# A change to a kernel

A Trainium2 kernel in raw Bass. Each change is traced through the code before it is run; then its result is given, and at the end why.

## The inputs

From the reference program:

~~~python
kernel_name = 'mk_adaln_ffn_d1_seqx_r2_412dc3'
~~~

The reference program's inputs, by name, type and shape:

~~~text
x: float32 [32, 128, 512]
itok_B_0_63: int32 [32]
L0_cond_W: float32 [64, 512, 512]
L0_cond_b: float32 [64, 512]
L0_ffn_w_gate: float32 [1536, 512]
L0_ffn_w_up: float32 [1536, 512]
L0_ffn_w_down: float32 [512, 1536]
~~~

## The kernel

This version passes the check below. Parts that the changes do not touch are left out, as marked.

~~~python
from contextlib import ExitStack
import concourse.bass as bass
from concourse import mybir
B, S, H = 32, 128, 512
CATS = 64
INNER = 1536
BLOCK = 32
P = 128
CHUNK = 512
CHUNKS = B * S // CHUNK
BPC = CHUNK // S
KH = H // P
NT = INNER // P
ROW = NT * CHUNK
PIECE_TILES = 3
PIECE = PIECE_TILES * CHUNK
Q = NT // PIECE_TILES
PIECES = Q * CHUNKS
WCOLS = INNER * H // P
WBLOCKS = WCOLS // BLOCK
TILE_BLOCKS = 512 // BLOCK
SLICES = 3
WSLICES = WCOLS // 512
BANKS = 6
PASS1 = (6, 5, 6, 5, 6, 6, 0, 0)
LEAD = 8
RING = 4
SPILLED = 19
KEPT = PIECES - SPILLED
AHEAD = 6
PASS2 = {5: (0, 0, 3, 4), 6: (4, 4, 4, 4), 7: (4, 4, 1, 0)}
MSLOTS = 4
ACT_MAG = 3
TURNED = 7
LOCAL = 4
LOADED = PIECES - LOCAL
UP_SLOTS = (5, 0, 1, 2, 3, 4, 6, 5, 0, 1, 2, 3, 4, 6, 5, 0, 1, 2, 3, 4, 6, 5, 0, 1, 2, 6, 3, 4)
EVEN_AT, ODD_AT = 21, 22
WARM = 11
ACT_QMAX = 32767.0
W_QMAX = 7.0
TINY = 1e-12
ROUND = 1.5 * 2.0 ** 23
ROUND32 = ROUND * 32
RMAX = bass.bass_isa.ReduceOp.max
def adaln_ffn(nc, x, cats, cond_w, cond_b, w_gate, w_up, w_down, out):
    f32, f16, i16 = mybir.dt.float32, mybir.dt.float16, mybir.dt.int16
    i32, u16, bf16 = mybir.dt.int32, mybir.dt.uint16, mybir.dt.bfloat16
    ALU, ACT, AX = mybir.AluOpType, mybir.ActivationFunctionType, mybir.AxisListType
    gate_dram = nc.dram_tensor("gate_scratch", (PIECES, P, PIECE), f32, kind="Internal").ap()
    up_dram = nc.dram_tensor("up_scratch", (PIECES, P, PIECE), f32, kind="Internal").ap()
    prod_dram = nc.dram_tensor("product_scratch", (SPILLED, P, PIECE), f32, kind="Internal").ap()
    ctx = ExitStack()
    with ctx:
        arena = ctx.enter_context(nc.sbuf_tensor("arena", [P, 207 * 1024], mybir.dt.uint8))
        base = nc.sbuf_base - 207 * 1024
        def place(name, offset, shape, dt):
            return nc.alloc_sbuf_tensor_at(name, [P] + shape, dt, offset=base + offset)
        K = 1024
        wt_gate = place("wt_gate", 0, [2, KH, INNER], f16)
        prod_ring = place("prod_ring", 0, [RING, PIECE], f32)
        prod_kept = place("prod_kept", 24 * K, [KEPT - 2 * RING, PIECE], f32)
        cond_head = place("cond_head", 24 * K, [CHUNKS - 1, KH, CHUNK], f32)
        xq_head = place("xq_head", 24 * K, [CHUNKS - 1, KH, 2, CHUNK], f16)
        bias_rows = place("bias_rows", 80 * K, [H], f32)
        onehot = place("onehot", 82 * K, [B], f32)
        xcode = place("xcode", 84 * K, [KH * CHUNK], i16)
        wd_tile = place("wd_tile", 88 * K, [INNER], f32)
        ramp = place("ramp", 94 * K, [32], f32)
        ramp_turned = place("ramp_turned", 94 * K + 128, [32], f32)
        code = place("code", 80 * K, [2, PIECE], i16)
        sigq = place("sigq", 86 * K, [PIECE], u16)
        cmag = place("cmag", 89 * K, [2, PIECE], i16)
        act_codes = place("act_codes", 0, [PIECES, PIECE], i16)
        wt_up = place("wt_up", 96 * K, [2, KH, INNER], f16)
        wt_down = place("wt_down", 120 * K, [2, NT, H], f16)
        w_ring = place("w_ring", 96 * K, [BPC, KH, H], f32)
        x_ring = place("x_ring", 128 * K, [BPC, H], f32)
        xt = place("xt", 136 * K, [2, KH, S], f32)
        R = 144 * K
        wf = place("wf", R, [WSLICES, 512], f32)
# ... lines 82 to 101 left out
        C = R + 56 * K
# ... lines 103 to 106 left out
        bias = place("bias", C + 5376, [B, KH], f32)
# ... lines 108 to 114 left out
        NS = 48
# ... lines 116 to 118 left out
        def cond_chunk_at(i):
            last = isinstance(i, int) and i == CHUNKS - 1
            return cond_last[:, 0:1, :, :] if last else cond_head[:, bass.ds(i, 1), :, :]
        def xq_at(i, part):
            last = isinstance(i, int) and i == CHUNKS - 1
            return xq_last[:, 0:1, :, part, :] if last else xq_head[:, bass.ds(i, 1), :, part, :]
        def act_piece(n):
            return act_codes[:, bass.ds(n, 1), :].rearrange("p a n -> p (a n)")
        def gate_piece(j):
            return (j + LEAD) % PIECES
        def product_at(j):
            if j >= PIECES - RING:
                return gate_ring[:, j % RING, :]
            return prod_ring[:, j % RING, :] if j < SPILLED + RING else prod_kept[:, j - SPILLED - RING, :]
        def back_slot(k):
            return (k + RING) % AHEAD
        def up_place(p):
            slot = UP_SLOTS[p]
            return up_ring[:, slot, :] if slot < AHEAD else up_extra[:, slot - AHEAD, :]
        def up_before(p):
            return max((i for i in range(p) if UP_SLOTS[i] == UP_SLOTS[p]), default=None)
        def up_count(p):
            return 16 * UP_SLOTS[:p + 1].count(UP_SLOTS[p])
        def max_piece(k):
            return (k + 2) % PIECES
        def load_of(k):
            return k if k < LOADED - 2 else k - LOCAL
        def max_of(p):
            return p if p < LOADED - 2 else p + LOCAL
        def up_again(q):
            return up_place(LOADED - 2 + q % 2)
        def gate_again(q):
            return (gate_odd if q % 2 else gate_even)[:, :]
        def o_slot(h, q):
            if h == 0:
                return o_even[:, q, :, :, :]
            return o_odd_head[:, q, :, :, :] if q < Q // 2 else o_odd_tail[:, q - Q // 2, :, :, :]
        def stored(n, side):
            return 16 * (PIECES // 2 * side + Q // 2 * (n // Q) + n % Q // 2 + 1)
        def mag_by_act(j):
            return j % ACT_MAG == 0
        def mags_to(j):
            return sum(mag_by_act(i) == mag_by_act(j) for i in range(j + 1))
        def due(count, at, of):
            return -(-(at + 1) * count // of) + -at * count // of
        names = iter(range(NS))
        def scalar_column():
            n = next(names)
            return scal[:, n:n + 1]
        psum = [ctx.enter_context(nc.psum_tensor(f"bank{n}", [P, CHUNK], f32)) for n in range(6)]
        wt_bank = ctx.enter_context(nc.psum_tensor("wt_bank", [P, 2, KH, P], f16))
        bias_bank = ctx.enter_context(nc.psum_tensor("bias_bank", [P, 512], f32))
        def up_bank(i, n):
            if isinstance(i, int) and i == 2 * CHUNKS - 1 and n >= BANKS:
                return bias_bank[:, :] if n % 2 else wt_bank[:, :, :, :].rearrange("p h k n -> p (h k n)").bitcast(f32)
            return psum[n % BANKS][:, :]
        def down_bank(h, r):
            if h == 0:
                return psum[r][:, :]
            if r < 2:
                return psum[BPC + r][:, :]
            if r == 2:
                return wt_bank[:, :, :, :].rearrange("p h k n -> p (h k n)").bitcast(f32)
            return bias_bank[:, :]
        TURN_BANKS = (wt_bank, bias_bank, psum[5], psum[4], psum[3], psum[2])
        def turn_bank(n):
            bank = TURN_BANKS[n if n < len(TURN_BANKS) else n % 2]
            if bank is wt_bank:
                return wt_bank[:, :, :, :]
            return bank[:, :].bitcast(f16).rearrange("p (h k n) -> p h k n", h=2, k=KH)
        def sem(name):
            return ctx.enter_context(nc.semaphore(name))
        idx_in, bias_in, wgate_in, wup_in = sem("idx_in"), sem("bias_in"), sem("wgate_in"), sem("wup_in")
        w_in = [sem(f"w_in{n}") for n in range(BPC)]
        x_in = [sem(f"x_in{n}") for n in range(BPC)]
        ident_made, kx_made = sem("ident_made"), sem("kx_made")
        onehot_made, bias_summed, bias_ready = sem("onehot_made"), sem("bias_summed"), sem("bias_ready")
        x_turned, x_copied = sem("x_turned"), sem("x_copied")
        cond_done, cond_copied = sem("cond_done"), sem("cond_copied")
        last_half_done, last_half_copied = sem("last_half_done"), sem("last_half_copied")
        w_scaled, w_rounded, w_stepped = sem("w_scaled"), sem("w_rounded"), sem("w_stepped")
        w_high, w_low = sem("w_high"), sem("w_low")
        w_turned, w_copied = sem("w_turned"), sem("w_copied")
        wt_ready = [sem(f"wt_ready{n}") for n in range(SLICES)]
        wscale_ready = sem("wscale_ready")
# ... lines 204 to 245 left out
        R_X, R_GATE, R_ACT, R_UP, R_PROD = 1, 2, 3, 4, 5
# ... lines 247 to 251 left out
        def piece_rows(dram, n):
            return dram[bass.ds(n, 1), :, :].rearrange("a p n -> (a p) n")
        def held(eng, value):
            if not isinstance(value, int):
                eng.compute_val(value)
            return value
        block = ctx.enter_context(nc.Block())
        @block.sync
        def _(sp):
            def load_x_batch(i, r, first):
                b = BPC * i + r
                if not first:
                    turned = held(sp, b - BPC + 1)
                    sp.wait_ge(idx_in, 16)
                    sp.wait_ge(x_turned, turned)
                sp.dma_start(x_ring[:, r, :],
                             x_flat[bass.ds(b, 1), :, :].rearrange("a s d -> (a s) d")).then_inc(x_in[r], 16)
            def load_w_batch(i, r, first):
                b = BPC * i + r
                cat = sp.value_load(cat_id[0:1, bass.ds(b, 1)], min_val=0, max_val=CATS - 1)
                sp.wait_ge(idx_in, 16)
                if not first:
                    sp.wait_ge(cond_done, b - BPC + 1)
                sp.dma_start(w_ring[:, r, :, :],
                             cond_w[bass.ds(cat, 1), :, :].rearrange("a (p k) h -> p (a k) h", k=KH))\
                    .then_inc(w_in[r], 16)
            sp.dma_start(cat_id[0:1, :], cats.rearrange("(a n) -> a n", a=1)).then_inc(idx_in, 16)
            for r in range(2):
                load_x_batch(0, r, True)
            sp.wait_ge(idx_in, 16)
            for r in range(BPC):
                load_w_batch(0, r, True)
                if r < BPC - 2:
                    load_x_batch(0, r + 2, True)
            def load_chunk(i, gate_parts):
                for r in range(BPC):
                    load_x_batch(i, r, False)
                    load_w_batch(i, r, False)
                    if r in gate_parts:
                        at = SLICES * gate_parts[r]
                        sp.dma_start(wf[:, at:at + SLICES, :], wg_view[:, at:at + SLICES, :]).then_inc(wgate_in, 16)
            load_chunk(1, {3: 0})
            load_chunk(2, {0: 1, 1: 2, 3: 3})
# ... lines 295 to 306 left out
            def load_gate(j):
                n = gate_piece(j)
                sp.wait_ge(stage_out[n % Q % 2], stored(n, 0))
                sp.dma_start(gate_ring[:, j % RING, :], piece_rows(gate_dram, n)).then_inc(gate_in[j % RING], 16)
            def store_product(j):
                sp.wait_ge(product_made, j + 1)
                sp.dma_start(piece_rows(prod_dram, j), prod_ring[:, j % RING, :]).then_inc(product_out[j % RING], 16)
# ... lines 314 to 328 left out
            def load_up(p):
                n, before = max_piece(max_of(p)), up_before(p)
                if p < AHEAD:
                    sp.wait_ge(act_made, PIECES - AHEAD + p + 1)
                elif before is not None:
                    sp.wait_ge(umag_made, max_of(before) + 1)
                else:
                    sp.wait_ge(tile_done, 2 * NT * CHUNKS)
                sp.wait_ge(stage_out[n % Q % 2], stored(n, 1))
                sp.dma_start(up_place(p), piece_rows(up_dram, n)).then_inc(up_in[UP_SLOTS[p]], 16)
            def load_gate_again(n, q):
                sp.dma_start(gate_again(q), piece_rows(gate_dram, n)).then_inc(gate_again_in[q % 2], 16)
            def load_again(n, q):
                sp.dma_start(up_again(q), piece_rows(up_dram, n)).then_inc(up_again_in[q % 2], 16)
                load_gate_again(n, q)
            def load_x(b, r):
                sp.dma_start(x_res[:, r % 2, :], x_flat[bass.ds(b, 1), :, :].rearrange("a s d -> (a s) d"))\
                    .then_inc(xres_in[r % 2], 16)
# ... lines 347 to 366 left out
            for n in range(Q + 1, 2 * Q + 1):
                sp.wait_ge(ucode_made, n + 1)
                sp.wait_ge(sgn_made, n + 1)
                load_again(n + 2, n)
            def finish_chunk(i, pairs_left, last):
                for r in range(BPC):
                    if r < pairs_left:
# ... lines 374 to 393 left out
        def _(pool):
            def over_partitions(which):
                pool.wait_ge(part_max, which + 1)
                nc.gpsimd.partition_all_reduce(am[which], pm[which], P, RMAX).then_inc(all_max, 1)
            for which in range(PROD + 1):
                over_partitions(which)
        @block.scalar
        def _(act):
            act.dma_start(cat_row[0:CATS, :], cats.rearrange("(a n) -> a n", a=1).to_broadcast([CATS, B]))\
                .then_inc(bias_in, 16)
            act.dma_start(bias_rows[0:CATS, :], cond_b).then_inc(bias_in, 16)
            def copy_xt(i, r, first):
                b = BPC * i + r
                act.wait_ge(x_turned, b + 1)
                if not first or r >= 2:
                    act.wait_ge(cond_done, b - 1)
                nc.scalar.activation(xt[:, r % 2, :, :], psum[4 + r % 2][:, :].rearrange("p (k s) -> p k s", k=KH),
                                     ACT.Copy).then_inc(x_copied, 1)
            def high_part(w, n, slot, used):
                act.wait_ge(w_stepped, WSLICES * w + n + 1)
                if used:
                    act.wait_ge(wt_ready[slot], used)
                nc.scalar.activation(wparts[:, bass.ds(slot, 1), 0, :].rearrange("p a c -> p (a c)"),
                                     wf[:, bass.ds(n, 1), :].rearrange("p a c -> p (a c)"),
                                     ACT.Copy, scale=w_mul[w]).then_inc(w_high, 1)
            def copy_wt(n):
                act.wait_ge(w_turned, n + 1)
                nc.scalar.activation(wt_gate[:, :, :, n * P:(n + 1) * P], turn_bank(n), ACT.Copy).then_inc(w_copied, 1)
            def turn_wt(w, it, j):
                n = WSLICES * w + SLICES * it + j
                act.wait_ge(w_low, n + 1)
                for h in range(2):
                    if w == 1:
                        dst = wt_up[:, h, :, bass.ds((SLICES * it + j) * P, P)]
                    else:
                        dst = wt_down[:, h, 4 * j:4 * j + 4, bass.ds(it * P, P)]
                    act.dma_start(dst, wparts[:, j, h, :], transpose=True).then_inc(wt_ready[j], 16)
            def cond_chunk(i, first, weights=None):
                for r in range(BPC):
                    copy_xt(i, r, first)
                    if weights == 1 and r == 1:
                        act.wait_ge(wscale_ready, 1)
                    if weights is not None and r >= weights:
                        high_part(0, BPC * (i - 4) + r - 1, BPC * (i - 4) + r - 1, 0)
# ... lines 438 to 447 left out
            for n in range(2):
                copy_wt(n)
            act.wait_ge(kx_made, 1)
            for k in range(1, KH):
                nc.scalar.activation(xcode[:, k * CHUNK:(k + 1) * CHUNK], cond_head[:, 0, k, :], ACT.Copy, scale=k_x)\
# ... lines 453 to 455 left out
            def copy_tile(i, n, first, dram, side):
                q, t = n // PIECE_TILES, NT * i + n
                done = 16 * (Q // 2) * i + 16 * (q // 2)
                if n % PIECE_TILES == 0 and (not first or q >= 2):
                    act.wait_ge(stage_out[q % 2], done)
                    act.wait_ge(piece_maxed, Q * i + q - 1)
                act.wait_ge(tile_done, t + 1)
# ... lines 463 to 495 left out
            def gate_code(j):
                act.wait_ge(scale_ready, R_GATE)
                act.wait_ge(gate_in[j % RING], 16 * (j // RING) + 16)
                if j >= 2:
                    act.wait_ge(sig_made, j - 1)
                    act.wait_ge(mag_scalar if mag_by_act(j - 2) else mag_vector, mags_to(j - 2))
                nc.scalar.activation(code[:, j % 2, :], gate_ring[:, j % RING, :], ACT.Copy, scale=k_g)\
                    .then_inc(code_made, 1)
            def sigmoid(j):
                act.wait_ge(code_made, j + 1)
                if j >= 2:
                    act.wait_ge(sigq_made, j - 1)
                nc.scalar.activation(sig[:, j % 2, :], code[:, j % 2, :], ACT.Sigmoid, scale=s_g)\
                    .then_inc(sig_made, 1)
            def code_magnitude(j):
                act.wait_ge(code_made, j + 1)
                if j >= 2:
                    act.wait_ge(product_made, j - 1)
                nc.scalar.activation(cmag[:, j % 2, :], code[:, j % 2, :], ACT.Abs).then_inc(mag_scalar, 1)
# ... lines 515 to 548 left out
            HEAD, TAIL = slice(0, CHUNK), slice(CHUNK, PIECE)
            def first_up_codes(cols, signs, codes):
                nc.scalar.activation(sgn[:, 0, cols], gate_again(0)[:, cols], ACT.Sign).then_inc(signs, 1)
                nc.scalar.activation(ocode[:, 0, cols], up_again(0)[:, cols], ACT.Copy, scale=k_u).then_inc(codes, 1)
            def up_codes(i, first):
                for q in range(1 if first else 0, Q):
                    act.wait_ge(gate_again_in[q % 2], 32 * i + (16 if q < 2 else 32))
                    if not first or q >= 2:
                        act.wait_ge(signed_made, Q * i + q - 1)
                    nc.scalar.activation(sgn[:, q % 2, :], gate_again(q), ACT.Sign).then_inc(sgn_made, 1)
                    if not first or q >= 2:
                        act.wait_ge(up_again_in[q % 2], 32 * i + (0 if q < 2 else 16))
                    if not first or q >= 2:
                        act.wait_ge(o_ready, Q * i + q - 1)
                    nc.scalar.activation(ocode[:, q % 2, :], up_again(q), ACT.Copy, scale=k_u)\
                        .then_inc(ucode_made, 1)
# ... lines 565 to 571 left out
            for k in range(PIECES - 2, PIECES):
                up_magnitude(k)
            first_up_codes(TAIL, sgn_made, ucode_made)
            act.wait_ge(umag_made, PIECES)
            up_codes(0, True)
            with act.Fori(1, CHUNKS) as i:
                up_codes(i, False)
        @block.tensor
        def _(pe):
            pe.wait_ge(ident_made, 1)
            def turn_x(i, r, first):
                b = BPC * i + r
                pe.wait_ge(x_in[r], 16 * i + 16)
                if not first or r >= 2:
                    pe.wait_ge(x_copied, b - 1)
                by_part = x_ring[:, r, :].rearrange("s (p k) -> s k p", k=KH)
                for k in range(KH):
                    mm = nc.tensor.transpose(psum[4 + r % 2][:, k * S:(k + 1) * S], by_part[:, k, :], ident32[:, :])
                mm.then_inc(x_turned, 1)
            def cond_matmul(i, r, first, last=False):
                b = BPC * i + r
                pe.wait_ge(x_copied, b + 1)
                pe.wait_ge(w_in[r], 16 * i + 16)
                if not first:
                    pe.wait_ge(cond_copied, b - BPC + 1)
                if last:
                    pe.wait_ge(cond_copied, B - BPC + 1)
                for m in range(KH):
                    bank = psum[0] if last and m < KH // 2 else psum[r]
                    for k in range(KH):
                        mm = nc.tensor.matmul(bank[:, m * S:(m + 1) * S], w_ring[:, r, k, m * P:(m + 1) * P],
                                              xt[:, r % 2, k, :], start=(k == 0), stop=(k == KH - 1))
                    if last and m == KH // 2 - 1:
                        mm.then_inc(last_half_done, 1)
                mm.then_inc(cond_done, 1)
            def turn_w(n):
                pe.wait_ge(w_low, n + 1)
                if n >= len(TURN_BANKS):
                    pe.wait_ge(w_copied, n - 5 if n < len(TURN_BANKS) + 2 else n - 1)
                elif TURN_BANKS[n] is psum[3]:
                    pe.wait_ge(cond_copied, B)
                elif TURN_BANKS[n] is psum[2]:
                    pe.wait_ge(cond_copied, B - 1)
                elif TURN_BANKS[n] is psum[4] or TURN_BANKS[n] is psum[5]:
                    pe.wait_ge(x_copied, B)
                for h in range(2):
                    for k in range(KH):
                        mm = nc.tensor.transpose(turn_bank(n)[:, h, k, :], wparts[:, n, h, k * P:(k + 1) * P], ident16[:, :])
                mm.then_inc(w_turned, 1)
            def cond_chunk(i, first, last):
                for r in range(BPC):
                    if r < BPC - 1:
                        turn_x(i, r + 1, first)
                    elif not last:
                        turn_x(i + 1, 0, False)
                    cond_matmul(i, r, first, last and r == BPC - 1)
            turn_x(0, 0, True)
            pe.wait_ge(onehot_made, 1)
            for m in range(KH):
                mm = nc.tensor.matmul(bias_bank[:, m * B:(m + 1) * B], bias_rows[0:CATS, m * P:(m + 1) * P],
                                      onehot[0:CATS, :], start=True, stop=True)
            mm.then_inc(bias_summed, 1)
            cond_chunk(0, True, False)
            with pe.Fori(1, CHUNKS - 1) as i:
                cond_chunk(i, False, False)
            cond_chunk(CHUNKS - 1, False, True)
            def tile_matmul(i, c, n, wt, first):
                t = NT * i + n
                bank = up_bank(i, n)
                if isinstance(i, int) and i == 2 * CHUNKS - 1 and n >= BANKS:
                    if n >= BANKS + 2:
                        pe.wait_ge(tile_copied, t - 1)
                elif not first or n >= BANKS:
                    pe.wait_ge(tile_copied, t - BANKS + 1)
                for k in range(KH):
# ... lines 647 to 652 left out
                    mm = nc.tensor.matmul(bank, w_lo, x_hi, start=False, stop=(k == KH - 1))
                mm.then_inc(tile_done, 1)
            def gate_chunk(i):
                first = isinstance(i, int) and i == 0
                if not first:
                    pe.wait_ge(xq_ready, KH + i)
                for n in range(NT):
                    if first:
                        pe.wait_ge(w_copied, max(n + 1, len(TURN_BANKS) if n >= 2 else 0))
                    tile_matmul(i, i, n, wt_gate, first)
                    if first and n < WSLICES - TURNED:
                        turn_w(TURNED + n)
            pe.wait_ge(ident_made, 2)
            for n in range(TURNED):
                turn_w(n)
# ... lines 668 to 678 left out
            def down_tile(h, q, r, t):
                k, bank = PIECE_TILES * q + t, down_bank(h, r)
                o_hi, o_lo = (o_slot(h, q)[:, part, t, r * P:(r + 1) * P] for part in range(2))
                nc.tensor.matmul(bank, o_hi, wt_down[:, 0, k, :], start=(k == 0), stop=False)
                nc.tensor.matmul(bank, o_hi, wt_down[:, 1, k, :], start=False, stop=False)
                return nc.tensor.matmul(bank, o_lo, wt_down[:, 0, k, :], start=False, stop=(k == NT - 1))
            def first_piece():
                for t in range(PIECE_TILES):
                    if t < PIECE_TILES - 1:
                        pe.wait_ge(third_ready, t + 1)
                    else:
                        pe.wait_ge(o_ready, 1)
                    for r in range(BPC):
                        mm = down_tile(0, 0, r, t)
                mm.then_inc(piece_used, 1)
            def down_quarter(i, h, q, first):
                pe.wait_ge(o_ready, Q * i + q + 1)
                for r in range(BPC):
                    if q == 0 and not first:
                        pe.wait_ge(y_made, BPC * (i - 2) + r + 1)
                    for t in range(PIECE_TILES):
                        mm = down_tile(h, q, r, t)
                    if q == Q - 1:
                        mm.then_inc(out_done, 1)
                if q < Q - 1:
                    mm.then_inc(piece_used, 1)
            for j in range(SLICES):
                pe.wait_ge(wt_ready[j], 64 * KH)
# ... lines 707 to 719 left out
                        down_quarter(2 * pair + h, h, q, False)
        @block.vector
        def _(dve):
            steps = [0]
            def link(ins):
                steps[0] += 1
                ins.then_inc(scalar_step, 1)
                dve.wait_ge(scalar_step, steps[0])
            V = nc.vector
            link(V.memset(ramp[:, 0:1], 0.0))
            link(V.memset(ident32[:, :], 0.0))
            for n in (1, 2, 4, 8, 16):
                link(V.tensor_scalar(ramp[:, n:2 * n], ramp[:, 0:n], float(n), None, ALU.add))
            link(V.transpose(ramp_turned[:, :], ramp[:, :]))
            for g in range(P // 32):
                mine = slice(32 * g, 32 * g + 32)
                done = V.tensor_scalar(ident32[mine, mine], ramp[mine, :], ramp_turned[mine, 0:1], None, ALU.is_equal)
                if g < P // 32 - 1:
                    link(done)
            done.then_inc(ident_made, 1)
            dve.wait_ge(ident_made, 1)
            for g in range(CATS // 32):
                mine = slice(32 * g, 32 * g + 32)
                link(V.tensor_scalar(part_f[mine, :], ramp_turned[mine, 0:1], 32.0 * g, None, ALU.add))
            V.tensor_copy(ident16[:, :], ident32[:, :]).then_inc(ident_made, 1)
            dve.wait_ge(bias_in, 32)
            link(V.tensor_copy(cat_f[0:CATS, :], cat_row[0:CATS, :]))
            V.tensor_scalar(onehot[0:CATS, :], cat_f[0:CATS, :], part_f[0:CATS, 0:1], None,
                            ALU.is_equal).then_inc(onehot_made, 1)
            def weight_steps(w, which):
                link(V.tensor_scalar(wstep[:, w, :], wstep[:, w, :], 1.0 / W_QMAX, TINY, ALU.mult, ALU.max))
                link(V.reciprocal(wrecip[:, w, :], wstep[:, w, :]))
                V.tensor_reduce(pm[which], wstep[:, w, :], AX.X, ALU.max).then_inc(part_max, 1)
            def weight_scale(w, which):
                dve.wait_ge(all_max, which + 1)
                mul_i, div_i, e_i = (a.bitcast(i32) for a in (w_mul[w], w_div[w], tmp[1]))
                link(V.tensor_scalar(tmp[0], am[which], W_QMAX, None, ALU.mult))
                link(V.tensor_scalar(e_i, tmp[0].bitcast(i32), 23, None, ALU.logical_shift_right))
                link(V.tensor_scalar(tmp[2].bitcast(i32), e_i, -1.0, 268.0, ALU.mult, ALU.add))
                link(V.tensor_scalar(mul_i, tmp[2].bitcast(i32), 23, None, ALU.logical_shift_left))
                link(V.tensor_scalar(tmp[2].bitcast(i32), e_i, 14.0, None, ALU.subtract))
                steps[0] += 1
                V.tensor_scalar(div_i, tmp[2].bitcast(i32), 23, None, ALU.logical_shift_left).then_inc(scalar_step, 1)
                dve.wait_ge(scalar_step, steps[0])
                V.tensor_copy(tmp[0], am[which]).then_inc(wscale_ready, 1)
            def blocks(a, w, n):
                return a[:, w, bass.ds(n * TILE_BLOCKS, TILE_BLOCKS)].unsqueeze(2).to_broadcast([P, TILE_BLOCKS, BLOCK])
            def quantise_slice(w, n):
                count = WSLICES * w + n + 1
                flat = wf[:, bass.ds(n, 1), :].rearrange("p a c -> p (a c)")
                by_block = wf[:, bass.ds(n, 1), :].rearrange("p a (g e) -> p (a g) e", e=BLOCK)
                V.tensor_tensor(by_block, by_block, blocks(wrecip, w, n), ALU.mult).then_inc(w_scaled, 1)
                dve.wait_ge(w_scaled, count)
                V.tensor_scalar(flat, flat, ROUND, ROUND, ALU.add, ALU.subtract).then_inc(w_rounded, 1)
                dve.wait_ge(w_rounded, count)
                V.tensor_tensor(by_block, by_block, blocks(wstep, w, n), ALU.mult).then_inc(w_stepped, 1)
            def low_part(w, n, slot):
                dve.wait_ge(w_high, WSLICES * w + n + 1)
                dve.wait_ge(w_stepped, WSLICES * w + n + 1)
                high, low = (wparts[:, bass.ds(slot, 1), h, :].rearrange("p a c -> p (a c)") for h in range(2))
                V.scalar_tensor_tensor(out=low, in0=wf[:, bass.ds(n, 1), :].rearrange("p a c -> p (a c)"),
                                       scalar=w_mul[w], in1=high, op0=ALU.mult, op1=ALU.subtract).then_inc(w_low, 1)
            def add_bias(i, r):
                b = BPC * i + r
                dve.wait_ge(cond_done, b + 1)
                V.tensor_tensor(cond_chunk_at(i)[:, :, :, r * S:(r + 1) * S].rearrange("p a k s -> p (a k) s"),
                                psum[r][:, :].rearrange("p (k s) -> p k s", k=KH),
                                bias[:, bass.ds(b, 1), :].rearrange("p a k -> p (a k)").unsqueeze(2).to_broadcast([P, KH, S]),
                                ALU.add).then_inc(cond_copied, 1)
            def cond_chunk(i, weights=None, between=None):
                for r in range(BPC):
                    if weights is not None:
                        n = BPC * (i - 4) + r
                        quantise_slice(0, n)
                        if r >= weights:
                            low_part(0, n - 2, n - 2)
                    add_bias(i, r)
                    if between:
                        between(r)
                dve.wait_ge(cond_copied, BPC * i + BPC)
                V.tensor_reduce(cond_max[:, bass.ds(i, 1)],
                                cond_chunk_at(i).rearrange("p a k s -> p (a k s)"),
                                AX.X, ALU.max, apply_absolute_value=True)
            dve.wait_ge(bias_summed, 1)
            link(V.tensor_copy(bias[:, :, :], bias_bank[:, 0:KH * B].rearrange("p (k b) -> p b k", k=KH)))
            cond_chunk(0)
            def gate_blocks(m):
                dve.wait_ge(wgate_in, 16 * m + 16)
                part = WBLOCKS // KH
                V.tensor_reduce(wstep[:, 0, m * part:(m + 1) * part],
                                wf[:, SLICES * m:SLICES * (m + 1), :].rearrange("p n (g e) -> p (n g) e", e=BLOCK),
                                AX.X, ALU.max, apply_absolute_value=True).then_inc(wblocks_maxed, 1)
            def in_chunk_3(r):
                if r < 3:
                    gate_blocks(r + 1)
                if r == 2:
                    dve.wait_ge(wblocks_maxed, KH)
                    weight_steps(0, WG)
                if r == 3:
                    weight_scale(0, WG)
# ... lines 820 to 823 left out
            with dve.Fori(5, CHUNKS - 1) as i:
                cond_chunk(i, 0)
            def last_max(at, cols, ks=slice(0, KH)):
                link(V.tensor_reduce(cond_max[:, at:at + 1], cond_last[:, 0, ks, cols], AX.XY, ALU.max,
                                     apply_absolute_value=True))
            old = (BPC - 1) * S
            for r in range(BPC - 1):
                if r < 2:
                    low_part(0, WSLICES - 2 + r, WSLICES - 2 + r)
                add_bias(CHUNKS - 1, r)
            dve.wait_ge(cond_copied, B - 1)
            last_max(CHUNKS - 1, slice(0, old))
            for half in range(2):
# ... lines 837 to 839 left out
                else:
                    dve.wait_ge(cond_done, B)
                V.tensor_tensor(cond_last[:, 0, ks, old:CHUNK],
                                psum[half * (BPC - 1)][:, ks.start * S:ks.stop * S].rearrange("p (k s) -> p k s", s=S),
                                bias[:, B - 1, ks].unsqueeze(2).to_broadcast([P, KH // 2, S]),
                                ALU.add).then_inc(cond_copied if half else last_half_copied, 1)
                if half == 0:
                    dve.wait_ge(last_half_copied, 1)
                else:
                    dve.wait_ge(cond_copied, B)
                last_max(CHUNKS + half, slice(old, CHUNK), ks)
            V.tensor_reduce(pm[COND], cond_max[:, :], AX.X, ALU.max).then_inc(part_max, 1)
            dve.wait_ge(all_max, COND + 1)
            link(V.tensor_scalar(s_x, am[COND], 1.0 / ACT_QMAX, TINY, ALU.mult, ALU.max))
            V.reciprocal(k_x, s_x).then_inc(kx_made, 1)
            dve.wait_ge(kx_made, 1)
            def split_codes(i, k=None):
                ks = slice(0, KH) if k is None else slice(k, k + 1)
                code = xcode[:, ks.start * CHUNK:ks.stop * CHUNK].rearrange("p (k s) -> p k s", s=CHUNK)
                count = KH + i if k is None else k + 1
                high, low = (xq_at(i, h)[:, :, ks, :].rearrange("p a k s -> p (a k) s") for h in range(2))
                V.tensor_scalar(high, code, ROUND32, ROUND32, ALU.add, ALU.subtract).then_inc(xhigh_made, 1)
                dve.wait_ge(xhigh_made, count)
                V.tensor_tensor(low, code, high, ALU.subtract).then_inc(xq_ready, 1)
                dve.wait_ge(xq_ready, count)
            def x_codes(i):
                whole = cond_chunk_at(i).rearrange("p a k s -> p (a k s)")
                V.tensor_scalar(xcode[:, :], whole, k_x, None, ALU.mult).then_inc(xcode_made, 1)
                dve.wait_ge(xcode_made, i + 1)
                split_codes(i)
            def piece_max(i, q, side):
                dve.wait_ge(tile_copied, NT * (CHUNKS * side + i) + PIECE_TILES * (q + 1))
                V.tensor_reduce(tile_max[:, side, bass.ds(Q * i + q, 1)], stage[:, q % 2, :, :].rearrange("p t c -> p (t c)"),
                                AX.X, ALU.max, apply_absolute_value=True).then_inc(piece_maxed, 1)
            def last_piece_max(side):
                for n, (a, b) in enumerate(((0, PIECE_TILES - 1), (PIECE_TILES - 1, PIECE_TILES))):
                    if n and side:
                        dve.wait_ge(tile_done, 2 * NT * CHUNKS)
                        part = up_bank(2 * CHUNKS - 1, NT - 1)
                    else:
                        dve.wait_ge(tile_copied, NT * CHUNKS * (side + 1) - PIECE_TILES + b)
                        part = stage[:, 1, a:b, :].rearrange("p t c -> p (t c)")
                    V.tensor_reduce(tile_max[:, side, PIECES - 1 + n:PIECES + n], part,
                                    AX.X, ALU.max, apply_absolute_value=True)\
                        .then_inc(piece_maxed if n else part_maxed, 1)
            def down_blocks(i):
                dve.wait_ge(wdown_tile_in, 16 * i + 16)
                V.tensor_reduce(wstep[:, 2, bass.ds(i * (WBLOCKS // KH), WBLOCKS // KH)],
                                wd_tile[:, :].rearrange("p (g e) -> p g e", e=BLOCK),
                                AX.X, ALU.max, apply_absolute_value=True).then_inc(wdown_maxed, 1)
            def gate_chunk(i, w):
                it = i if w == 1 else i - 4
# ... lines 892 to 904 left out
            def late_chunk(i, w, which):
# ... lines 906 to 919 left out
                if w == 1:
                    down_blocks(i)
            V.tensor_scalar(xcode[:, 0:CHUNK], cond_head[:, 0, 0, :], k_x, None, ALU.mult).then_inc(xcode_made, 1)
            dve.wait_ge(xcode_made, 1)
            for k in range(KH):
# ... lines 925 to 944 left out
            def step_from_max(which, values, unit, step, factor, meanwhile=None):
                V.tensor_reduce(pm[which], values, AX.X, ALU.max).then_inc(part_max, 1)
                if meanwhile:
                    meanwhile()
                dve.wait_ge(all_max, which + 1)
                link(V.tensor_scalar(step, am[which], per_code, TINY, ALU.mult, ALU.max))
                link(V.reciprocal(tmp[1], step))
                V.tensor_scalar(factor, tmp[1], unit, None, ALU.mult).then_inc(scale_ready, 1)
# ... lines 953 to 961 left out
            def code_magnitude(j):
                dve.wait_ge(code_made, j + 1)
                if j >= 2:
                    dve.wait_ge(product_made, j - 1)
                V.tensor_scalar(cmag[:, j % 2, :], code[:, j % 2, :], -1.0, None, ALU.mult).then_inc(neg_made, 1)
                dve.wait_ge(neg_made, mags_to(j))
                V.tensor_tensor(cmag[:, j % 2, :], code[:, j % 2, :], cmag[:, j % 2, :], ALU.max).then_inc(mag_vector, 1)
# ... lines 969 to 1031 left out
            def product_max(k):
                dve.wait_ge(umag_made, k + 1)
                if k >= 2:
                    dve.wait_ge(max_used, k - 1)
                V.tensor_tensor_reduce(junk[:, k % 2, :], act_piece(max_piece(k)), umag[:, k % MSLOTS, :], 1.0, 0.0,
                                       ALU.mult, ALU.max, o_max[:, k:k + 1]).then_inc(max_used, 1)
# ... lines 1038 to 1042 left out
            def signed_up(i, q):
                dve.wait_ge(ucode_made, Q * i + q + 1)
                dve.wait_ge(sgn_made, Q * i + q + 1)
                V.tensor_tensor(ocode[:, q % 2, :], ocode[:, q % 2, :], sgn[:, q % 2, :], ALU.mult).then_inc(signed_made, 1)
            def signed_third(t):
                cols = slice(t * CHUNK, (t + 1) * CHUNK)
                if t < 2:
                    dve.wait_ge(ucode_made if t else head_codes, 1)
                    dve.wait_ge(sgn_made if t else head_signs, 1)
                V.tensor_tensor(ocode[:, 0, cols], ocode[:, 0, cols], sgn[:, 0, cols], ALU.mult)\
                    .then_inc(signed_made if t == PIECE_TILES - 1 else third_signed, 1)
            step_from_max(PROD, o_max[:, :], c_o, s_o, k_o, lambda: signed_third(0))
            dve.wait_ge(scale_ready, R_PROD)
            def first_codes():
                for t in range(PIECE_TILES):
                    cols, last = slice(t * CHUNK, (t + 1) * CHUNK), t == PIECE_TILES - 1
                    high, low = (o_slot(0, 0)[:, part, t, :] for part in range(2))
                    if t:
                        signed_third(t)
                    dve.wait_ge(signed_made if last else third_signed, 1 if last else t + 1)
                    V.scalar_tensor_tensor(out=ocode[:, 0, cols], in0=act_codes[:, 0, cols], scalar=k_o,
                                           in1=ocode[:, 0, cols], op0=ALU.mult, op1=ALU.mult)\
                        .then_inc(prod_used if last else third_coded, 1)
                    dve.wait_ge(prod_used if last else third_coded, 1 if last else t + 1)
                    V.tensor_scalar(high, ocode[:, 0, cols], ROUND32, ROUND32, ALU.add, ALU.subtract)\
                        .then_inc(ohigh_made if last else third_high, 1)
                    dve.wait_ge(ohigh_made if last else third_high, 1 if last else t + 1)
                    V.tensor_tensor(low, ocode[:, 0, cols], high, ALU.subtract)\
                        .then_inc(o_ready if last else third_ready, 1)
                signed_up(0, 1)
                V.tensor_scalar(k_y, s_o, w_div[2], None, ALU.mult).then_inc(ky_made, 1)
            def product_codes(i, q, h, first, last=False):
                n = Q * i + q
                high, low = (o_slot(h, q)[:, part, :, :].rearrange("p t c -> p (t c)") for part in range(2))
# ... lines 1077 to 1093 left out
            def finish_tile(i, r, h, first):
                dve.wait_ge(out_done, BPC * i + r + 1)
                dve.wait_ge(xres_in[r % 2], 32 * i + (16 if r < 2 else 32))
                if not first or r >= 2:
                    dve.wait_ge(y_out_done[r % 2], 32 * i + (0 if r < 2 else 16))
                V.scalar_tensor_tensor(out=y_out[:, r % 2, :], in0=down_bank(h, r), scalar=k_y, in1=x_res[:, r % 2, :],
                                       op0=ALU.mult, op1=ALU.add).then_inc(y_made, 1)
            for h in range(2):
                for q in range(Q):
# ... lines 1103 to 1108 left out
            dve.wait_ge(ky_made, 1)
            def down_pair(pair, first, last):
                for h in range(2):
                    i = 2 * pair + h
                    for q in range(Q):
                        product_codes(i, q, h, False, last and h == 1)
                        finish_tile(i - 2, q, h, first and h == 0)
# ... lines 1116 to 1122 left out
_INS = ['x', 'itok_B_0_63', 'L0_cond_W', 'L0_cond_b', 'L0_ffn_w_gate', 'L0_ffn_w_up', 'L0_ffn_w_down']
_OUTS = [((B, S, H), 'float32')]
def kernel(**inputs):
# ... lines 1126 to 1131 left out
    for name in _INS:
        a = _np.ascontiguousarray(inputs[name])
        arrays[f"in_{name}_dram"] = a
        args.append(nc.dram_tensor(f"in_{name}_dram", a.shape, _mybir.dt.from_np(a.dtype), kind="ExternalInput").ap())
    for i, (shape, dtype) in enumerate(_OUTS):
        dt = _mybir.dt.from_np(_np.dtype(dtype))
        args.append(nc.dram_tensor(f"out_{i}_dram", shape, dt, kind="ExternalOutput").ap())
# ... lines 1139 to 1143 left out
~~~

## The check

Each version is built for the chip and then run in the instruction-level simulator with its race detector on. The run must end, and the outputs must be finite and agree with the reference within bounds. A version can fail by a data race, a semaphore race, a deadlock, NaN or inf, wrong values, a read of memory that it has not written, or a refusal by the build. The simulator fills memory that was never written with NaN and refuses most reads of bytes that still belong to an earlier tile.

## Change 1, to the kernel above

~~~diff
--- before.py
+++ after.py
@@ -32,6 +32,7 @@
 MSLOTS = 4
 ACT_MAG = 3
 TURNED = 7
+HALVED = 2
 LOCAL = 4
 LOADED = PIECES - LOCAL
 UP_SLOTS = (5, 0, 1, 2, 3, 4, 6, 5, 0, 1, 2, 3, 4, 6, 5, 0, 1, 2, 3, 4, 6, 5, 0, 1, 2, 6, 3, 4)
@@ -68,6 +69,7 @@
         wd_tile = place("wd_tile", 88 * K, [INNER], f32)
         ramp = place("ramp", 94 * K, [32], f32)
         ramp_turned = place("ramp_turned", 94 * K + 128, [32], f32)
+        spare = place("spare", 95 * K, [CHUNK], f16)
         code = place("code", 80 * K, [2, PIECE], i16)
         sigq = place("sigq", 86 * K, [PIECE], u16)
         cmag = place("cmag", 89 * K, [2, PIECE], i16)
@@ -172,6 +174,9 @@
             if isinstance(i, int) and i == 2 * CHUNKS - 1 and n >= BANKS:
                 return bias_bank[:, :] if n % 2 else wt_bank[:, :, :, :].rearrange("p h k n -> p (h k n)").bitcast(f32)
             return psum[n % BANKS][:, :]
+        wt_bank32 = wt_bank[:, :, :, :].rearrange("p h k n -> p (h k n)").bitcast(f32)
+        def half_bank(r, m):
+            return ((psum[0], psum[2], psum[3], wt_bank32), (psum[1], bias_bank, psum[0], wt_bank32))[r][m]
         def down_bank(h, r):
             if h == 0:
                 return psum[r][:, :]
@@ -190,8 +195,10 @@
             return ctx.enter_context(nc.semaphore(name))
         idx_in, bias_in, wgate_in, wup_in = sem("idx_in"), sem("bias_in"), sem("wgate_in"), sem("wup_in")
         w_in = [sem(f"w_in{n}") for n in range(BPC)]
+        w_head_in = [sem(f"w_head_in{n}") for n in range(HALVED)]
+        halves_copied = sem("halves_copied")
         x_in = [sem(f"x_in{n}") for n in range(BPC)]
-        ident_made, kx_made = sem("ident_made"), sem("kx_made")
+        ident_made, kx_made, spare_made = sem("ident_made"), sem("kx_made"), sem("spare_made")
         onehot_made, bias_summed, bias_ready = sem("onehot_made"), sem("bias_summed"), sem("bias_ready")
         x_turned, x_copied = sem("x_turned"), sem("x_copied")
         cond_done, cond_copied = sem("cond_done"), sem("cond_copied")
@@ -272,17 +279,20 @@
                 sp.wait_ge(idx_in, 16)
                 if not first:
                     sp.wait_ge(cond_done, b - BPC + 1)
-                sp.dma_start(w_ring[:, r, :, :],
-                             cond_w[bass.ds(cat, 1), :, :].rearrange("a (p k) h -> p (a k) h", k=KH))\
-                    .then_inc(w_in[r], 16)
+                rows = cond_w[bass.ds(cat, 1), :, :].rearrange("a (p k) h -> p (a k) h", k=KH)
+                if first and r < HALVED:
+                    sp.dma_start(w_ring[:, r, 0:KH // 2, :], rows[:, 0:KH // 2, :]).then_inc(w_head_in[r], 16)
+                    sp.dma_start(w_ring[:, r, KH // 2:KH, :], rows[:, KH // 2:KH, :]).then_inc(w_in[r], 16)
+                else:
+                    sp.dma_start(w_ring[:, r, :, :], rows).then_inc(w_in[r], 16)
             sp.dma_start(cat_id[0:1, :], cats.rearrange("(a n) -> a n", a=1)).then_inc(idx_in, 16)
             for r in range(2):
                 load_x_batch(0, r, True)
             sp.wait_ge(idx_in, 16)
             for r in range(BPC):
                 load_w_batch(0, r, True)
-                if r < BPC - 2:
-                    load_x_batch(0, r + 2, True)
+                if 1 <= r < BPC - 1:
+                    load_x_batch(0, r + 1, True)
             def load_chunk(i, gate_parts):
                 for r in range(BPC):
                     load_x_batch(i, r, False)
@@ -578,6 +588,11 @@
                 up_codes(i, False)
         @block.tensor
         def _(pe):
+            def spare_matmuls(count):
+                for _ in range(count):
+                    nc.tensor.matmul(psum[1][:, :], spare[:, 0:P], spare[:, :], start=True, stop=True)
+            pe.wait_ge(spare_made, 1)
+            spare_matmuls(8)
             pe.wait_ge(ident_made, 1)
             def turn_x(i, r, first):
                 b = BPC * i + r
@@ -588,7 +603,7 @@
                 for k in range(KH):
                     mm = nc.tensor.transpose(psum[4 + r % 2][:, k * S:(k + 1) * S], by_part[:, k, :], ident32[:, :])
                 mm.then_inc(x_turned, 1)
-            def cond_matmul(i, r, first, last=False):
+            def cond_matmul(i, r, first, last=False, between=None):
                 b = BPC * i + r
                 pe.wait_ge(x_copied, b + 1)
                 pe.wait_ge(w_in[r], 16 * i + 16)
@@ -603,6 +618,23 @@
                                               xt[:, r % 2, k, :], start=(k == 0), stop=(k == KH - 1))
                     if last and m == KH // 2 - 1:
                         mm.then_inc(last_half_done, 1)
+                    if between and m == KH // 2 - 1:
+                        between()
+                mm.then_inc(cond_done, 1)
+            def cond_halves(r, between):
+                pe.wait_ge(x_copied, r + 1)
+                for ks in (range(KH // 2), range(KH // 2, KH)):
+                    if ks.start and between:
+                        between()
+                    pe.wait_ge(w_in[r] if ks.start else w_head_in[r], 16)
+                    for m in range(KH):
+                        if r and m == 1:
+                            pe.wait_ge(bias_ready, 1)
+                        if r and m == 2:
+                            pe.wait_ge(halves_copied, 1)
+                        for k in ks:
+                            mm = nc.tensor.matmul(half_bank(r, m)[:, m * S:(m + 1) * S], w_ring[:, r, k, m * P:(m + 1) * P],
+                                                  xt[:, r % 2, k, :], start=(k == 0), stop=(k == KH - 1))
                 mm.then_inc(cond_done, 1)
             def turn_w(n):
                 pe.wait_ge(w_low, n + 1)
@@ -618,6 +650,19 @@
                     for k in range(KH):
                         mm = nc.tensor.transpose(turn_bank(n)[:, h, k, :], wparts[:, n, h, k * P:(k + 1) * P], ident16[:, :])
                 mm.then_inc(w_turned, 1)
+            def sum_bias_and_turn():
+                pe.wait_ge(onehot_made, 1)
+                for m in range(KH):
+                    mm = nc.tensor.matmul(bias_bank[:, m * B:(m + 1) * B], bias_rows[0:CATS, m * P:(m + 1) * P],
+                                          onehot[0:CATS, :], start=True, stop=True)
+                mm.then_inc(bias_summed, 1)
+                turn_x(0, 1, True)
+            def first_cond_chunk():
+                cond_halves(0, sum_bias_and_turn)
+                cond_halves(1, lambda: turn_x(0, 2, True))
+                pe.wait_ge(cond_copied, 1)
+                cond_matmul(0, 2, True, False, lambda: turn_x(0, 3, True))
+                cond_matmul(0, 3, True, False, lambda: turn_x(1, 0, False))
             def cond_chunk(i, first, last):
                 for r in range(BPC):
                     if r < BPC - 1:
@@ -626,12 +671,9 @@
                         turn_x(i + 1, 0, False)
                     cond_matmul(i, r, first, last and r == BPC - 1)
             turn_x(0, 0, True)
-            pe.wait_ge(onehot_made, 1)
-            for m in range(KH):
-                mm = nc.tensor.matmul(bias_bank[:, m * B:(m + 1) * B], bias_rows[0:CATS, m * P:(m + 1) * P],
-                                      onehot[0:CATS, :], start=True, stop=True)
-            mm.then_inc(bias_summed, 1)
-            cond_chunk(0, True, False)
+            spare_matmuls(5)
+            first_cond_chunk()
+            pe.wait_ge(cond_copied, HALVED)
             with pe.Fori(1, CHUNKS - 1) as i:
                 cond_chunk(i, False, False)
             cond_chunk(CHUNKS - 1, False, True)
@@ -726,6 +768,7 @@
                 ins.then_inc(scalar_step, 1)
                 dve.wait_ge(scalar_step, steps[0])
             V = nc.vector
+            V.memset(spare[:, :], 0.0).then_inc(spare_made, 1)
             link(V.memset(ramp[:, 0:1], 0.0))
             link(V.memset(ident32[:, :], 0.0))
             for n in (1, 2, 4, 8, 16):
@@ -782,6 +825,14 @@
             def add_bias(i, r):
                 b = BPC * i + r
                 dve.wait_ge(cond_done, b + 1)
+                if isinstance(i, int) and b < HALVED:
+                    for m in (0, 3, 1, 2):
+                        done = V.tensor_scalar(cond_head[:, 0, m, r * S:(r + 1) * S], half_bank(r, m)[:, m * S:(m + 1) * S],
+                                               bias[:, b, m:m + 1], None, ALU.add)
+                        if m == 3:
+                            done.then_inc(halves_copied, 1)
+                    done.then_inc(cond_copied, 1)
+                    return
                 V.tensor_tensor(cond_chunk_at(i)[:, :, :, r * S:(r + 1) * S].rearrange("p a k s -> p (a k) s"),
                                 psum[r][:, :].rearrange("p (k s) -> p k s", k=KH),
                                 bias[:, bass.ds(b, 1), :].rearrange("p a k -> p (a k)").unsqueeze(2).to_broadcast([P, KH, S]),
@@ -801,7 +852,8 @@
                                 cond_chunk_at(i).rearrange("p a k s -> p (a k s)"),
                                 AX.X, ALU.max, apply_absolute_value=True)
             dve.wait_ge(bias_summed, 1)
-            link(V.tensor_copy(bias[:, :, :], bias_bank[:, 0:KH * B].rearrange("p (k b) -> p b k", k=KH)))
+            V.tensor_copy(bias[:, :, :], bias_bank[:, 0:KH * B].rearrange("p (k b) -> p b k", k=KH)).then_inc(bias_ready, 1)
+            dve.wait_ge(bias_ready, 1)
             cond_chunk(0)
             def gate_blocks(m):
                 dve.wait_ge(wgate_in, 16 * m + 16)
~~~

### Trace

1. Hunks in order.
- `HALVED = 2`.
- `spare`: SBUF at 95 K, 512 f16.
- `wt_bank32` and `half_bank(r, m)`: psum[0..3], `bias_bank`, `wt_bank`.
- New semaphores `w_head_in[0..1]`, `halves_copied`, `spare_made`.
- `load_w_batch`: batches 0 and 1 split into two DMAs; x loads 2 and 3 issued one trip later.
- PE: 8 spare matmuls, then 5 more, into psum[1].
- `cond_matmul` gains `between`; `cond_halves` is new.
- PE: `sum_bias_and_turn` and `first_cond_chunk` replace `cond_chunk(0, True, False)`; a `cond_copied >= 2` wait comes before the Fori.
- DVE: memset of `spare`; `add_bias` for b=0,1 becomes four `tensor_scalar`; the bias copy signals `bias_ready` instead of `link`.

2. Does `spare` overlap something live? It takes 1024 bytes, 95 K to 96 K. `ramp_turned` ends at 94 K + 256, `wd_tile` at 94 K, `cmag` at 89 K + 6 K = 95 K; `wt_up` and `w_ring` begin at 96 K. `act_codes` is 32 × 3 K from 0 and covers it, but is written only in the later act phase. The PE reads of `spare` precede `cond_done`, and DVE writes `act_codes` only after its `cond_done` waits, so that overwrite is ordered.

3. Is `spare` written before it is read? `V.memset(spare[:, :], 0.0).then_inc(spare_made, 1)` is DVE's first instruction, and PE waits `spare_made >= 1`. A 128-column f16 stationary and a 512-column moving operand give one 2 KiB bank of f32, which is legal. The later five also write psum[1]. Its next user is `half_bank(1, 0)` with start at k=0, on the same engine. Per the Trainium skill's tensor engine page, matmuls start and complete in program order, so that write lands afterwards.

4. Are the loads complete? The trips issue w0; w1, x2; w2, x3; w3, with x0 and x1 before. All eight are there. For b=0 the head (k=0,1) raises `w_head_in[0]` to 16 and the tail (k=2,3) raises `w_in[0]` to 16. `cond_halves` waits the head before k=0,1 and the tail before k=2,3, so each half is read after its full 16. In chunk 1 the wait on `w_in[0]` is 16·1+16 = 32, matching one further load. That load overwrites the slot after `cond_done >= 1`, which the last matmul of `cond_halves(0)` gives. The two DMAs have different semaphores, so neither count fills the other.

5. Can the split accumulation lose partial sums? On the PSUM page a first matmul clears the written bits of its whole bank over its quadrants, so two open groups that both begin with `start=True` must not share one. For r=0 the open groups sit in psum[0], psum[2], psum[3] and `wt_bank`: four different banks. Between the halves PE writes `bias_bank` and psum[5]. For r=1 they are psum[1], `bias_bank`, psum[0], `wt_bank`, again four, and the interleaved `turn_x(0, 2)` writes psum[4]. No open group is cleared.

6. Does r=1 overwrite r=0 before it is read?
- psum[1] held only zeros.
- `bias_bank` (m=1): PE waits `bias_ready >= 1`, signalled by the bias copy itself.
- psum[0] (m=2) and `wt_bank` (m=3): PE waits `halves_copied >= 1`. DVE goes m=0, 3, 1, 2 and signals on m=3. VectorE is strict FIFO, so the m=0 read is over too. The m=1 and m=2 reads still running touch psum[2] and psum[3], not written by r=1, so there is no bank conflict.
The second `halves_copied` increment needs `cond_done >= 2`, after both waits.

7. Batches 2 and 3 write psum[2] and psum[3] after `pe.wait_ge(cond_copied, 1)`. The increment is on m=2, DVE's last op for b=0, so all r=0 reads are over. Chunk 1, r=0 would wait only for `cond_copied >= 1`, while psum[0] is still read for b=1, m=2. `pe.wait_ge(cond_copied, HALVED)` before the loop requires 2 and closes this; it also frees `bias_bank` and `wt_bank` for the later `turn_w`.

8. Can the order on PE deadlock?
- `cond_halves(0)` needs `x_copied` 1 after `turn_x(0, 0)`. `onehot_made` depends on DVE and ACT's DMAs, not PE.
- `turn_x(0, 1)` gives `x_turned` 2, hence `x_copied` 2 for `cond_halves(1)`. Its `bias_ready` needs only `bias_summed`; `halves_copied` needs `cond_done` 1. Both were issued earlier.
- `turn_x(0, 2)` needs `x_copied` 1. ACT copies it after `cond_done >= 1`.
- `turn_x(0, 3)`, inside batch 2, needs `x_copied` 2; its copy needs `cond_done` 2, already given.
- `turn_x(1, 0)`, inside batch 3, needs `x_copied` 3 and `x_in[0]` 32. SP issues that load once `x_turned >= 1`, ahead of its `cond_done` waits.
The chain progresses, and psum[4] is rewritten only after the copy of b=2.

9. Are the PE `mm` handles right? `turn_x` and `sum_bias_and_turn` have their own locals, and `cond_matmul` sets `mm` again for m=2,3 after `between`. `cond_done` stays on the last matmul.

10. DVE operands: in0 is one f32 PSUM slice, the scalar is `bias[:, b, m:m+1]` f32 in SBUF, the output is `cond_head[:, 0, m, r*S:(r+1)*S]`. These are the elements the old form wrote for chunk 0. `wt_bank32` is 512 f32 columns, the same view that `up_bank` uses. Bias is read after `dve.wait_ge(bias_ready, 1)`. Dropping `link` removes one `scalar_step` increment together with its `steps` count, so later links agree. `cond_copied` still rises once per batch, and the chunk maximum waits for 4.

11. ACT's partly omitted chunk code and the left-out semaphore list cannot be checked; `bias_ready` already existed but no printed line used it.

12. Weighing: no fault followed. The riskiest access is PE's r=1 write into psum[0] and `wt_bank`; `pe.wait_ge(halves_copied, 1)` closes it, and the `cond_copied` wait for 2 closes its counterpart in chunk 1. The forecast is a pass.

Verdict before the run: it passes the check (chance of passing: 87 in 100).

### Result

The version passed the check. It also gave the right result on a Trainium2 chip.

## Why change 1 passed

A near version failed with a data race:

~~~text
PsumBankConflict: PSUM bank conflict (core 0): PE WRITE(bank2) and the earlier DVE READ(bank2) both use PSUM bank 2, partitions 0-31, and nothing orders them: the earlier instruction is DVE instruction #22 and engine PE is only synchronized with DVE instructions through #21.
Prior Instruction I-4571 : DVE TensorScalarPtr out=[dt.float32@cond_head_52_set+512:[[14336, 128], [1, 128]]] in=[dt.float32@bank2_set+128:[[512, 128], [1, 128]], dt.float32@bias_95_set+1:[[128, 128], [1, 1]]] op0=AluOpType.add reverse0=False op1=AluOpType.bypass reverse1=False apply_transpose=False is_tensor_scalar_addr=False is_scalar_tensor_tensor=False is_tensor_tensor_scan=False negate_second_output=False 
[cut]
~~~

From that version to this one:

~~~diff
--- before.py
+++ after.py
@@ -661,4 +661,5 @@
                 cond_halves(0, sum_bias_and_turn)
                 cond_halves(1, lambda: turn_x(0, 2, True))
+                pe.wait_ge(cond_copied, 1)
                 cond_matmul(0, 2, True, False, lambda: turn_x(0, 3, True))
                 cond_matmul(0, 3, True, False, lambda: turn_x(1, 0, False))
~~~

The riskiest place is batch 2's `cond_matmul(0, 2, True, ...)`. With `first` true it skips its own `cond_copied` wait, yet it writes `psum[2]`, which the change now also uses as `half_bank(0, 1)`.

Before that point PE has waited for `halves_copied >= 1`, signalled on m=3 in the DVE order 0, 3, 1, 2. The reads for m=1 (`psum[2]`) and m=2 (`psum[3]`) come after that signal. The added `pe.wait_ge(cond_copied, 1)` waits for the increment on m=2, DVE's last read for batch 0.

The near version lacks only this line. Its message names a DVE read of `bank2_set+128`, written to `cond_head_52_set+512` with `bias_95_set+1`: batch 0, m=1. That read is DVE #22, and PE is synchronized only through #21, which fits the m=3 signal. The printed part of the message gives no PE instruction id; in the code, batch 2's matmul is the first PE write to `psum[2]` after batch 0's own. For batch 3 and `psum[3]` the same exposure follows from the code, not run.

The PSUM page of the Trainium skill gives the rule: order engines by bank × quadrant, since disjoint columns still collide. In the kernel before the change each batch of chunk 0 had its own `psum[r]`, and chunk 1 waited `cond_copied >= b - BPC + 1`.

The trace in hindsight. The forecast was right. Step 7 decided it: it states that batches 2 and 3 write `psum[2]` and `psum[3]`, and that the `cond_copied` wait for 1 rests on m=2, DVE's last op for batch 0. Step 6 supplies the other half, that `halves_copied` leaves the m=1 and m=2 reads running.

Step 12 ranked the `halves_copied` wait as the riskiest closing line; the near run broke at the wait that step 7 had quoted.

Step 11 set aside the left-out lines, including the declarations and the omitted ACT lines; the passing result settles that doubt for the build and the simulator.

To carry over. When a change spreads one accumulation over banks that later matmuls use, check that the semaphore those matmuls wait on is raised after the last read of each reused bank. An increment in the middle of a series of reads covers only the reads up to it.
